# A change to a kernel

A Trainium2 kernel in raw Bass. Each change is traced through the code before it is run; then its result is given, and at the end why.

## The inputs

The reference program's inputs, by name, type and shape:

~~~text
x: float32 [4, 256, 256]
ctx_2048: float32 [4, 256, 256]
mask_Bx1xS2_ff0: float32 [4, 1, 256]
L0_attn_Wq_w: float32 [256, 256]
L0_attn_Wdkv_w: float32 [64, 256]
L0_attn_Wuk_w: float32 [256, 64]
L0_attn_Wuv_w: float32 [256, 64]
L0_attn_Wo_w: float32 [256, 256]
L0_ffn_w_gate_up: float32 [2048, 256]
L0_ffn_w_proj: float32 [256, 1024]
~~~

## The kernel

This version passes the check below. Parts that the changes do not touch are left out, as marked.

~~~python
from contextlib import ExitStack
import numpy as np
import concourse.bass as bass
from concourse import mybir
F32 = mybir.dt.float32
F32R = mybir.dt.float32r
BF16 = mybir.dt.bfloat16
I32 = mybir.dt.int32
U16 = mybir.dt.uint16
ALU = mybir.AluOpType
ACT = mybir.ActivationFunctionType
AX_X = mybir.AxisListType.X
P = 128
B, T, C = 4, 256, 256
HEADS, HS, NL = 16, 16, 64
HID = 1024
QB = T // P
NT = B * QB
CC = C // P
PARTS = 3
Q_PART = (0, 0, 0, 1, 1, 2)
ROWS = HS * len(Q_PART)
MROWS = 2
VW = 32
SCALE = float(HS) ** -0.5
MASK = -3.0e38
LN_EPS = 1e-5
RMS_EPS = float(np.finfo(np.float32).eps)
# ... lines 29 to 31 left out
MAGIC_MIN = 1.5 * 2.0 ** 14
EXPONENT, ONE_AND_HALF = 0x7F800000, 0x00400000
GROUP = 64
WCH = 512
NGU = 2 * HID // P * C // WCH
NWP = C // P * HID // WCH
NW = NGU + NWP
WG = WCH // GROUP
TERN = 257.0 / 512.0
PAIRS = HEADS // 2
NP_ = B * PAIRS
GROUPS = HEADS // 4
PTN = 5
HALF = 512
NJ = HID // P
RING = 3
HR = 3
FILLS = 12
def weight_steps():
    w = []
    for c in range(NW + 2):
        if c < NW:
            w += [("wA", c), ("wB", c), ("wC", c)]
        if 1 <= c <= NW:
            w.append(("wD", c - 1))
        if c >= 2:
            w.append(("wT", c - 2))
    return w
def steps():
    side = weight_steps()
    def some(n):
        taken = side[:n]
        del side[:n]
        return taken
    s = [("xT", 0), ("wqT",), ("wdT",), ("xT", 1), ("keT",), ("ckv", 0), ("proj", "q", 0), ("proj", "k", 0)]
    s += some(2) + [("xT", 2), ("ckv", 1), ("woT",)] + some(2) + [("proj", "q", 1), ("proj", "k", 1)]
    s += some(2) + [("veff",), ("xT", 3), ("ckv", 2), ("V", 0)] + some(2) + [("proj", "q", 2), ("proj", "k", 2)]
    s += some(2)
    fill = {1: [("ckv", 3)], 3: [("proj", "q", 3), ("proj", "k", 3)], 6: [("V", 1)], 8: [("V", 2)], 10: [("V", 3)]}
    for n in range(FILLS):
        s += [("S", 0, n)] + fill.get(n, []) + some(1)
    s += [("Ms", 0), ("M", 0), ("ctxmax",)] + some(4)
    for b in range(B):
        side += [("cq1", b), ("cq2", b), ("cq3", b)]
    fills = (3, 3, 2, 2, 2, 0, 0, 0)
    todo = {}
    def later(gp, *what):
        todo.setdefault(gp, []).extend(what)
    for gp in range(NP_ + 5):
        b, i = divmod(gp, PAIRS)
        s_steps = []
        if gp < NP_:
            s.append(("ST", gp))
            if b + 1 < B:
                n0 = sum(fills[:i])
                s_steps = [("S", b + 1, n) for n in range(n0, n0 + fills[i])]
        s += s_steps[:1] + some(1)
        if gp >= 3 and (gp - 3) % 2 == 0 and (gp - 3) // 2 < NP_ // 2:
            g = (gp - 3) // 2
            s.append(("PV", g))
            last = g == NP_ // 2 - 1
            later(gp + 1, ("YT", g), ("res", g))
            if g % GROUPS == GROUPS - 1:
                n = g // GROUPS
                if n < B - 1:
                    later(gp + 3, ("sta", n), ("rs", n))
                    later(gp + 5, ("nrm", n))
                    later(gp + 6, ("xb", n))
                else:
                    later(gp + 1, ("sta", n), ("rs", n), ("nrm", n), ("xb", n))
        s += s_steps[1:2] + some(0 if b + 1 < B and i < 5 else 2) + s_steps[2:]
        if b + 1 < B and i in (4, 5):
            s.append(("Ms" if i == 4 else "M", b + 1))
        s += todo.pop(gp, [])
    assert not side and not todo
    s.append(("amax",))
    s += [("q2", 0), ("tq", 0), ("q2", 1), ("xa", 0), ("rs2", 0), ("tq", 1), ("n2", 0), ("xa", 1), ("rs2", 1), ("tx", 0), ("n2", 1), ("tx", 1)]
    late = {0: [("q2a", 2)], 1: [("q2b", 2), ("q2c", 2)], 2: [("tq", 2), ("q2a", 3), ("q2b", 3)], 3: [("xa", 2), ("rs2", 2), ("q2c", 3)],
            4: [("n2", 2), ("tq", 3)], 5: [("tx", 2), ("xa", 3), ("rs2", 3)], 6: [("n2", 3)], 7: [("tx", 3)],
            NJ + 2: [("rms", 0)], NJ + 3: [("ln3a", 0)], NJ + 4: [("ln3b", 0), ("ln3a", 1)], NJ + 5: [("ln3b", 1), ("ln3a", 2)],
            NJ + 6: [("ln3b", 2), ("ln3a", 3)], NJ + 7: [("ln3b", 3)]}
    for u in range(2 * NJ + 2):
        if u < 2 * NJ:
            s.append(("gu", u))
        if u >= 2:
            s.append(("pr", u - 2))
        s += late.get(u, [])
    s += [("rms", 1)] + [("ln3a", n) for n in range(4, 8)] + [("ln3b", n) for n in range(4, 8)]
    return s
STEPS = steps()
def plan_banks():
    uses, last, full = {}, [None] * 8, [0] * 8
    ring_a = ring = 0
    for st in STEPS:
        kind = st[0]
        fulls = 2 if kind in ("PV", "ctxmax", "amax") else 1
        if kind in ("xT", "wqT", "wdT", "keT", "ckv", "proj", "woT", "veff", "V"):
            bank, ring_a = ring_a % 6, ring_a + 1
        elif kind in ("ctxmax", "S", "M", "wT", "amax", "tq", "xa", "tx"):
            bank, ring = 6 + ring % 2, ring + 1
        elif kind in ("ST", "gu"):
            bank = 2 * (st[1] % 2)
        elif kind == "PV":
            bank = 4 + st[1] % 2
        elif kind == "rms":
            bank = 0
        else:
            continue
        banks = [bank, bank + 1] if kind in ("ST", "gu") else [bank]
        before = [last[k] for k in banks if last[k]]
        uses[st] = {"bank": bank, "before": sorted(set(before), key=before.index),
                    "full": [full[bank] + n + 1 for n in range(fulls)]}
        for k in banks:
            last[k] = st
        full[bank] += fulls
    for half in range(2):
        banks = [4 + 2 * half, 5 + 2 * half]
        uses[("out", half)] = {"bank": banks[0], "before": [last[k] for k in banks]}
    return uses
USES = plan_banks()
def layer(nc, x, ctx_in, bias, wq, wdkv, wuk, wuv, wo, wgu, wp, out):
    with ExitStack() as stack:
        def sb(name, shape, dt=F32):
            return stack.enter_context(nc.sbuf_tensor(name, shape, dt))
        def sem(name):
            return stack.enter_context(nc.semaphore(name))
        bounce = {t: nc.dram_tensor(f"{t}_bounce", [B, PARTS, CC, P, T], BF16, kind="Internal").ap() for t in "qk"}
        x_tiles = x.rearrange("b (q p) c -> p (b q) c", p=P)
        out_tiles = out.rearrange("b (q p) c -> p (b q) c", p=P)
        with ExitStack() as first:
            def early(name, shape, dt=F32):
                return first.enter_context(nc.sbuf_tensor(name, shape, dt))
            wq_sb = early("wq_sb", [P, CC, C])
# ... lines 165 to 179 left out
        with ExitStack() as first:
            stacked = {t: first.enter_context(nc.sbuf_tensor(f"{t}_stacked", [ROWS + MROWS, RING, HEADS, T], BF16)) for t in "qk"}
# ... lines 182 to 186 left out
        h = sb("h", [P, 2, HALF])
        h_sq = sb("h_sq", [P, 2, HALF])
        sumsq = sb("sumsq", [P, 2, HALF])
        sb("rest_of_stacked", [P, (2 * HEADS * RING * T * 2 - 4 * (2 * CC * B * T + (2 * HR + 4 * 2) * HALF)) // 4])
        x_sb = sb("x_sb", [P, NT, C])
# ... lines 192 to 197 left out
        maskT_b = sb("maskT_b", [P, P], BF16)
        ones = sb("ones", [P, P])
        minus_half = sb("minus_half", [P, NT])
        xT = sb("xT", [P, CC, B * T])
# ... lines 202 to 233 left out
        wguT = sb("wguT", [P, CC, 2 * HID], F32R)
        wpT = sb("wpT", [P, NJ, C], F32R)
        silu_first = sb("silu_first", [P, 1])
        ms = sb("ms", [P, 2, 4])
        rrms = sb("rrms", [P, 2, 4])
        z3, y3 = z2, x1b
        psum = stack.enter_context(nc.psum_tensor("psum", [P, 8 * 512], F32))
        def bank(k, n=1):
            return psum[:, 512 * k:512 * (k + n)]
# ... lines 243 to 300 left out
        hlo_done = sem("hlo_done")
        hsq_done = sem("hsq_done")
        sumsq_done = sem("sumsq_done")
        ms_done = sem("ms_done")
        rrms_done = sem("rrms_done")
# ... lines 306 to 309 left out
        block = stack.enter_context(nc.Block())
        def when_full(eng, st, n=0):
            u = USES[st]
            eng.wait_ge(full[u["bank"]], u["full"][n])
            return u["bank"]
        def last_reader(st):
            kind, n = st[0], st[-1]
            if kind in evac:
                return evac[kind], n + 1 if len(st) > 1 else 1
            return {
                "proj": lambda: (part_lo, 2 * n + 1 + "qk".index(st[1])),
# ... lines 321 to 326 left out
                "wT": lambda: (wT_done, n + 1),
                "tq": lambda: (qxT_done, n + 1),
                "xa": lambda: (z2_done, n + 1),
                "tx": lambda: (x2lo_done, n + 1),
                "gu": lambda: (h_done, n + 1),
                "rms": lambda: (ms_done, n + 1),
            }[kind]()
        def take(eng, st):
            for before in USES[st]["before"]:
                eng.wait_ge(*last_reader(before))
            return USES[st]["bank"]
        tok = lambda b: slice(b * T, (b + 1) * T)
        @block.sync
        def _(sp):
# ... lines 341 to 349 left out
            for b in range(B):
                for n, t in enumerate("qk"):
                    sp.wait_ge(part_hi, 4 * b + 3 + n)
                    sp.wait_ge(part_third, 2 * b + 1 + n)
# ... lines 354 to 357 left out
                for t in "qk":
                    sp.wait_ge(bounced[t][b], 16)
                    rows = bounce[t][b].rearrange("n c p t -> n (c p t)").rearrange("n (s k) -> n s k", s=HS)
                    for part in range(PARTS):
                        first, n = Q_PART.index(part), Q_PART.count(part)
                        src = rows[0:n] if t == "k" else rows[part:part + 1].to_broadcast([n, HS, HEADS * T])
                        sp.dma_start(stacked[t][HS * first:HS * (first + n), b % RING].rearrange("r h t -> r (h t)"),
                                     src).then_inc(restacked[t][b], 16)
            for half in range(2):
                for i in range(4):
                    n = 4 * half + i
                    sp.wait_ge(y3_done, n + 1)
                    sp.dma_start(out_tiles[:, n, :], y3[:, n, :]).then_inc(stored, 16)
            sp.wait_ge(stored, 16 * NT)
        @block.gpsimd
        def _(pool):
            nc.gpsimd.memset(ident[:], 0.0).then_inc(const_raw, 1)
            pool.wait_ge(const_raw, 1)
            nc.gpsimd.affine_select(out=ident[:], in_=ident[:], compare_op=ALU.not_equal, fill=1.0, base=0,
                                    pattern=[[-1, P]], channel_multiplier=1).then_inc(ident_done, 1)
            nc.gpsimd.memset(ones_b, 1.0).then_inc(ones_b_done, 1)
            nc.gpsimd.memset(ident_b[:], 0.0).then_inc(const_raw, 1)
            nc.gpsimd.memset(mask_b[:], 0.0).then_inc(const_raw, 1)
            nc.gpsimd.memset(maskT_b[:], 0.0).then_inc(const_raw, 1)
            pool.wait_ge(const_raw, 4)
            nc.gpsimd.affine_select(out=ident_b[:], in_=ident_b[:], compare_op=ALU.not_equal, fill=1.0, base=0,
                                    pattern=[[-1, P]], channel_multiplier=1).then_inc(const_done, 1)
            nc.gpsimd.affine_select(out=mask_b[:], in_=mask_b[:], compare_op=ALU.is_ge, fill=MASK, base=0,
                                    pattern=[[-1, P]], channel_multiplier=1).then_inc(const_done, 1)
            nc.gpsimd.affine_select(out=maskT_b[:], in_=maskT_b[:], compare_op=ALU.is_ge, fill=MASK, base=0,
                                    pattern=[[1, P]], channel_multiplier=-1).then_inc(const_done, 1)
            nc.gpsimd.memset(ones[:], 1.0).then_inc(const_done, 1)
            nc.gpsimd.memset(minus_half[:], -0.5).then_inc(const_done, 1)
            pool.wait_ge(ld["x0"], 16)
            for n in range(2):
                half = slice(n * NGU // 2, (n + 1) * NGU // 2)
                nc.gpsimd.dma_start(w_sb[:, half, :].rearrange("p a n -> p (a n)").rearrange("p (r c) -> p r c", c=C),
                                    wgu[n * HID:(n + 1) * HID].rearrange("(r p) c -> p r c", p=P)).then_inc(ld[f"wgu{n}"], 16)
            nc.gpsimd.memset(v_aug[:], 0.0).then_inc(const_raw, 1)
            pool.wait_ge(const_raw, 5)
            nc.gpsimd.memset(v_aug[:, :, :, HS:HS + 1], 1.0).then_inc(v_cleared, 1)
            nc.gpsimd.dma_start(w_sb[:, NGU:NW, :].rearrange("p a n -> p (a n)").rearrange("p (r c) -> p r c", c=HID),
                                wp.rearrange("(r p) c -> p r c", p=P)).then_inc(ld["wp"], 16)
            n_rs, n_mv = [0], [0]
            def rsqrt_of(first, n):
                n_rs[0] += 1
                n_mv[0] += n
                pool.wait_ge(mv_done, n_mv[0])
                cols = slice(first, first + n)
                nc.gpsimd.tensor_scalar(var_eps[:, cols], meanvar[:, cols, 1], LN_EPS, None, ALU.add).then_inc(vare_done, 1)
                pool.wait_ge(vare_done, n_rs[0])
                nc.gpsimd.tensor_tensor(rstd[:, cols], var_eps[:, cols], minus_half[:, cols], ALU.pow).then_inc(rstd_done, 1)
            for st in STEPS:
                kind = st[0]
                if kind == "proj" and st[1] == "k":
                    b = st[2]
                    for n, t in enumerate("qk"):
                        pool.wait_ge(part_hi, 4 * b + 3 + n)
                        nc.gpsimd.tensor_tensor(parts[t][:, b % 2, 2].rearrange("p c t -> p (c t)"), rest[t][:],
                                                parts[t][:, b % 2, 1].rearrange("p c t -> p (c t)"), ALU.subtract).then_inc(part_third, 1)
                elif kind == "wB":
                    c = st[1]
                    pool.wait_ge(wsel_done, 2 * c + 1)
                    if c >= 2:
                        pool.wait_ge(wtern_done, c - 1)
                    nc.gpsimd.tensor_tensor(w_delta[:, c % 2], w_signed[:, c % 2], w_sb[:, c], ALU.subtract).then_inc(wdelta_done, 1)
                elif kind == "wC":
                    c = st[1]
                    pool.wait_ge(wdelta_done, c + 1)
                    nc.gpsimd.tensor_tensor(w_delta[:, c % 2], w_sb[:, c], w_delta[:, c % 2], ALU.add).then_inc(wback_done, 1)
                elif kind == "res":
                    g = st[1]
                    b, hg = divmod(g, GROUPS)
                    pool.wait_ge(y_done, g + 1)
                    part = (slice(None), slice(2 * b, 2 * b + 2), slice(4 * HS * hg, 4 * HS * (hg + 1)))
                    nc.gpsimd.tensor_tensor(y_sb[part], y_sb[part], x_sb[part], ALU.add).then_inc(resid_done, 1)
                elif kind in ("rs", "rs2"):
                    rsqrt_of(2 * st[1], 2)
                elif kind == "xb":
                    b = st[1]
                    two = slice(2 * b, 2 * b + 2)
                    pool.wait_ge(x1_done, 2 * b + 2)
                    if b == 0:
                        pool.wait_ge(ld["bias"], 16)
                    nc.gpsimd.tensor_tensor(x1b[:, two], x1[:, two],
                                            bias_sb[:, b:b + 1, :].to_broadcast([P, 2, C]), ALU.add).then_inc(x1b_done, 1)
                elif kind == "cq3":
                    b = st[1]
                    pool.wait_ge(minus_q_done, b + 1)
                    nc.gpsimd.tensor_scalar(qctx[:, b].rearrange("p c n -> p (c n)"), minus_q[:, b % 2], FP8_MAX, -FP8_MAX,
                                            ALU.min, ALU.max).then_inc(qctx_done, 1)
                elif kind == "pr":
                    half, j = divmod(st[1], NJ)
                    u = st[1]
                    pool.wait_ge(hsq_done, u + 1)
                    if j == 0:
                        nc.gpsimd.memset(sumsq[:, half], 0.0).then_inc(sumsq_done, 1)
                    pool.wait_ge(sumsq_done, u + half + 1)
                    nc.gpsimd.tensor_tensor(sumsq[:, half], sumsq[:, half], h_sq[:, u % 2], ALU.add).then_inc(sumsq_done, 1)
                elif kind == "rms":
                    half = st[1]
                    pool.wait_ge(ms_done, half + 1)
                    nc.gpsimd.tensor_tensor(rrms[:, half], ms[:, half], minus_half[:, 0:4], ALU.pow).then_inc(rrms_done, 1)
                elif kind == "ln3a":
                    rsqrt_of(st[1], 1)
        @block.scalar
        def _(act):
            act.dma_start(wq_sb[:], wq.rearrange("(o p) c -> p o c", p=P)).then_inc(ld["wq"], 16)
            act.dma_start(wuv_sb[:], wuv.rearrange("(o p) l -> p o l", p=P)).then_inc(ld["wuv"], 16)
            act.dma_start(wo_sb[:], wo.rearrange("(o p) c -> p o c", p=P)).then_inc(ld["wo"], 16)
            act.dma_start(bias_sb[:], bias.rearrange("b o n -> o b n").to_broadcast([P, B, C])).then_inc(ld["bias"], 16)
            def copy_out(st, dst, src, done):
                when_full(act, st)
                nc.scalar.activation(dst, src, ACT.Copy).then_inc(done, 1)
            def tail_of_unit(act, u):
                act.wait_ge(h_done, u + 1)
                if u >= HR:
                    act.wait_ge(proj_read, u - HR + 1)
                nc.scalar.activation(h_hi[:, u % HR], h[:, u % 2], ACT.Copy).then_inc(hhi_done, 1)
                if u >= 2:
                    act.wait_ge(sumsq_done, u - 1 + (u - 2) // NJ + 1)
                nc.scalar.activation(h_sq[:, u % 2], h[:, u % 2], ACT.Square).then_inc(hsq_done, 1)
            for st in STEPS:
                kind = st[0]
                k = USES[st]["bank"] if st in USES else None
                if kind == "xT":
                    copy_out(st, xT[:, :, tok(st[1])], bank(k).rearrange("p (c t) -> p c t", c=CC), evac["xT"])
                elif kind == "wqT":
                    copy_out(st, wqT[:].rearrange("p c (s h) -> p c s h", s=HS),
                             bank(k).rearrange("p (c h s) -> p c s h", c=CC, s=HS), evac["wqT"])
                elif kind == "woT":
                    copy_out(st, woT[:].rearrange("p c o -> p (c o)"), bank(k), evac["woT"])
                elif kind == "keT":
                    copy_out(st, keT[:].rearrange("p (s h) -> p s h", s=HS), bank(k)[0:NL, 0:C].rearrange("p (h s) -> p s h", s=HS), evac["keT"])
                elif kind == "veff":
                    copy_out(st, veff[:], bank(k)[0:NL, 0:C], evac["veff"])
                elif kind == "V":
                    b = st[1]
                    act.wait_ge(v_cleared, 1)
                    copy_out(st, v_aug[:, 2 * b:2 * b + 2, :, 0:HS],
                             bank(k).rearrange("p (t h d) -> p t h d", t=QB, d=HS), evac["V"])
                elif kind == "proj" and st[1] == "k":
                    b = st[2]
                    for t in "qk":
                        when_full(act, ("proj", t, b))
                        if b >= 2:
                            act.wait_ge(bounced[t][b - 2], 16)
                        src = bank(USES[("proj", t, b)]["bank"])
                        nc.scalar.activation(parts[t][:, b % 2, 0].rearrange("p c t -> p (c t)"), src, ACT.Copy).then_inc(part_hi, 1)
                    for t in "qk":
                        act.wait_ge(part_lo, 2 * b + 1 + "qk".index(t))
                        nc.scalar.activation(parts[t][:, b % 2, 1].rearrange("p c t -> p (c t)"), rest[t][:], ACT.Copy).then_inc(part_hi, 1)
                elif kind == "M":
                    b = st[1]
                    when_full(act, st)
                    src = bank(k)[0:MROWS * HEADS, :].bitcast(BF16)[:, 0:T]
                    nc.scalar.activation(negT[:, b], src, ACT.Copy).then_inc(negT_done, 1)
                    act.wait_ge(negT_done, b + 1)
                    act.dma_start(stacked["q"][ROWS:ROWS + MROWS, b % RING], negT[:, b]).then_inc(neg_rows[b], 16)
                elif kind == "ST":
                    gp = st[1]
                    when_full(act, st)
                    if gp >= PTN:
                        g = (gp - PTN) // 2
                        act.wait_ge(full[USES[("PV", g)]["bank"]], USES[("PV", g)]["full"][0])
                    nc.scalar.activation(probs[:, gp % PTN], bank(k, 2)[:, 0:6 * P], ACT.Exp, scale=SCALE)\
                        .then_inc(exp_done, 1)
                elif kind == "PV":
                    g = st[1]
                    when_full(act, st, 0)
                    if g >= 2:
                        act.wait_ge(full[USES[("PV", g - 2)]["bank"]], USES[("PV", g - 2)]["full"][1])
                    nc.scalar.activation(yT_sb[:, g % 2], bank(k)[:, 0:T], ACT.Copy).then_inc(yT_done, 1)
                elif kind == "wT":
                    c = st[1]
                    when_full(act, st)
                    src = bank(k).bitcast(BF16)[:, 0:WCH]
                    if c < NGU:
                        dst = wguT[:, :, 2 * c * P:2 * (c + 1) * P].rearrange("p c (r n) -> p r c n", r=2)
                        src = src.rearrange("p (r c n) -> p r c n", r=2, c=CC)
                    else:
                        d, j0 = (c - NGU) // 2, 4 * ((c - NGU) % 2)
                        dst = wpT[:, j0:j0 + 4, d * P:(d + 1) * P]
                        src = src.rearrange("p (j n) -> p j n", j=4)
                    nc.scalar.activation(dst, src, ACT.Copy).then_inc(wT_done, 1)
                elif kind == "amax":
                    act.wait_ge(exp_done, NP_)
                    act.wait_ge(const_done, 5)
                    nc.scalar.activation(silu_first[:], ones[:, 0:1], ACT.Silu).then_inc(silu_ready, 1)
                elif kind in ("cq1", "q2", "q2a"):
                    n, b = (st[1], st[1]) if kind == "cq1" else (B + st[1], st[1])
                    which = 0 if kind == "cq1" else 1
                    src = ctx_sb[:, b] if kind == "cq1" else x1[:, 2 * b:2 * b + 2]
                    act.wait_ge(scale_step, 5 * which + 5)
                    if n >= 2:
# ... lines 553 to 556 left out
                elif kind == "tx":
                    b = st[1]
                    when_full(act, st)
                    nc.scalar.activation(x2hi[:, :, tok(b)], bank(k).rearrange("p (c t) -> p c t", c=CC), ACT.Copy).then_inc(x2hi_done, 1)
                elif kind == "gu":
                    u = st[1]
                    when_full(act, st)
                    if u >= 2:
                        act.wait_ge(h_done, u - 1)
                    nc.scalar.activation(gate[:, u % 2], bank(k), ACT.Silu).then_inc(gate_done, 1)
                    if u >= 1:
                        tail_of_unit(act, u - 1)
                    if u == 2 * NJ - 1:
                        tail_of_unit(act, u)
        @block.vector
        def _(dve):
            def copy_out(st, dst, src, done):
                when_full(dve, st)
                nc.vector.tensor_copy(dst, src).then_inc(done, 1)
            def statistics(first, count, z, done, of_done):
                dve.wait_ge(done, of_done)
                for n in range(first, first + count):
                    ins = nc.vector.bn_stats(stats[:, n, :], z[:, n, :])
                    ins.then_inc(stats_done, 1)
                bn["stats"] += count
                dve.wait_ge(stats_done, bn["stats"])
                for n in range(first, first + count):
                    nc.vector.bn_aggr(meanvar[:, n, :], stats[:, n, :]).then_inc(mv_done, 1)
                bn["mv"] += count
            def normalise(first, count, dst, z, done):
                bn["rstd"] += 1
                dve.wait_ge(rstd_done, bn["rstd"])
                for n in range(first, first + count):
                    nc.vector.tensor_scalar(dst[:, n, :], z[:, n, :], meanvar[:, n, 0:1], rstd[:, n:n + 1],
                                            ALU.subtract, ALU.mult).then_inc(done, 1)
            def scales(which, st):
                k = when_full(dve, st, 0)
                nc.vector.tensor_reduce(amax_row[0:1, which:which + 1], bank(k)[0:1, 0:P], AX_X, ALU.max).then_inc(amax_row_done, 1)
                when_full(dve, st, 1)
                q = [quant[:, which, n:n + 1] for n in range(5)]
                n = 5 * which
# ... lines 598 to 606 left out
            def magic_of(n):
                dve.wait_ge(scaled_done, 2 * n + 1)
                if n >= 2:
                    dve.wait_ge(minus_q_done, n - 1)
                nc.vector.tensor_scalar(magic[:, n % 2].bitcast(I32), scaled[:, n % 2, 1].bitcast(I32), EXPONENT, ONE_AND_HALF,
                                        ALU.bitwise_and, ALU.bitwise_or).then_inc(magic_done, 1)
            def shift_by(n):
                dve.wait_ge(scaled_done, 2 * n + 2)
                dve.wait_ge(magic_done, n + 1)
                nc.vector.scalar_tensor_tensor(out=shifted[:, n % 2], in0=magic[:, n % 2], scalar=MAGIC_MIN, in1=scaled[:, n % 2, 0],
                                               op0=ALU.max, op1=ALU.add).then_inc(shift_done, 1)
            def round_fp8(n):
                dve.wait_ge(shift_done, n + 1)
                if n >= 2:
                    if n - 2 < B:
                        dve.wait_ge(qctx_done, n - 1)
                    else:
                        when_full(dve, ("tq", n - 2 - B))
                nc.vector.scalar_tensor_tensor(out=minus_q[:, n % 2], in0=magic[:, n % 2], scalar=MAGIC_MIN, in1=shifted[:, n % 2],
                                               op0=ALU.max, op1=ALU.subtract).then_inc(minus_q_done, 1)
            def low_part(u):
                dve.wait_ge(hhi_done, u + 1)
                if u >= HR:
                    dve.wait_ge(proj_read, u - HR + 1)
                nc.vector.tensor_tensor(h_lo[:, u % HR], h[:, u % 2], h_hi[:, u % HR].bitcast(F32), ALU.subtract).then_inc(hlo_done, 1)
# ... lines 632 to 634 left out
            for st in STEPS:
                kind = st[0]
                k = USES[st]["bank"] if st in USES else None
                if kind == "wdT":
                    copy_out(st, wdT[:].rearrange("p c l -> p (c l)"), bank(k)[:, 0:CC * NL], evac["wdT"])
                elif kind == "ckv":
                    copy_out(st, ckvT[:, tok(st[1])], bank(k)[0:NL, 0:T], evac["ckv"])
                elif kind == "ctxmax":
                    dve.wait_ge(ld["ctx"], 16)
                    nc.vector.tensor_reduce(amax1[:, 0:1], ctx_sb[:].rearrange("p b c n -> p (b c n)"), AX_X, ALU.max,
                                            apply_absolute_value=True).then_inc(amax1_done, 1)
                    scales(0, st)
                elif kind == "proj" and st[1] == "k":
# ... lines 648 to 653 left out
                        nc.vector.tensor_tensor(rest[t][:], bank(USES[pst]["bank"]),
                                                          parts[t][:, b % 2, 0].rearrange("p c t -> p (c t)"), ALU.subtract)\
                            .then_inc(part_lo, 1)
                elif kind == "S":
# ... lines 658 to 660 left out
                    nc.vector.tensor_reduce(neg_max[:, b, qb, h0:h0 + nh], bank(k).rearrange("p (h t) -> p h t", h=nh),
                                                      AX_X, ALU.max, negate=True).then_inc(max_done, 1)
                elif kind == "Ms":
                    b = st[1]
# ... lines 665 to 686 left out
                elif kind == "nrm":
# ... lines 688 to 690 left out
                    nc.vector.tensor_reduce(amax4[:, b:b + 1], x1[:, 2 * b:2 * b + 2, :].rearrange("p t c -> p (t c)"), AX_X, ALU.max,
                                            apply_absolute_value=True).then_inc(amax_done, 1)
                elif kind == "wA":
                    c = st[1]
                    dve.wait_ge(ld[f"wgu{2 * c // NGU}"] if c < NGU else ld["wp"], 16)
                    if c >= 2:
                        dve.wait_ge(wsel_done, 2 * c - 2)
                    nc.vector.tensor_scalar(w_abs[:, c % 2].bitcast(U16), w_sb[:, c].bitcast(U16), 0x7FFF, None,
                                            ALU.bitwise_and).then_inc(wabs_done, 1)
                    dve.wait_ge(wabs_done, c + 1)
                    nc.vector.tensor_reduce(w_sum[:, c % 2], grouped(w_abs[:, c % 2]), AX_X, ALU.add).then_inc(wsum_done, 1)
                    dve.wait_ge(wsum_done, c + 1)
                    nc.vector.tensor_scalar(w_scale[:, c % 2], w_sum[:, c % 2], 1.0 / GROUP, 1e-8, ALU.mult, ALU.max).then_inc(wscale_done, 1)
# ... lines 704 to 746 left out
                elif kind == "xa":
# ... lines 748 to 751 left out
                    nc.vector.scalar_tensor_tensor(out=z2[:, 2 * b:2 * b + 2, :].rearrange("p t c -> p (t c)"), in0=bank(k),
                                                             scalar=inv[:, 0:1], in1=x1b[:, 2 * b:2 * b + 2, :].rearrange("p t c -> p (t c)"),
                                                             op0=ALU.mult, op1=ALU.add).then_inc(z2_done, 1)
                    statistics(2 * b, 2, z2, z2_done, b + 1)
                elif kind == "n2":
# ... lines 757 to 762 left out
                elif kind == "gu":
                    u = st[1]
                    dve.wait_ge(gate_done, u + 1)
                    if u >= 2:
                        dve.wait_ge(hsq_done, u - 1)
                        dve.wait_ge(hlo_done, u - 1)
                    nc.vector.tensor_tensor(h[:, u % 2], gate[:, u % 2], bank(k + 1), ALU.mult).then_inc(h_done, 1)
# ... lines 770 to 778 left out
                elif kind == "ln3a":
# ... lines 780 to 782 left out
                    if i == 0:
                        dve.wait_ge(proj_read, NJ * (half + 1))
                        dve.wait_ge(rrms_done, half + 1)
                    nc.vector.scalar_tensor_tensor(out=z3[:, n, :], in0=o[:, C * i:C * (i + 1)], scalar=rrms[:, half, i:i + 1],
                                                   in1=x2[:, n, :], op0=ALU.mult, op1=ALU.add).then_inc(z3_done, 1)
                    statistics(n, 1, z3, z3_done, n + 1)
                elif kind == "ln3b":
                    normalise(st[1], 1, y3, z3, y3_done)
        @block.tensor
        def _(pe):
            pe.wait_ge(ident_done, 1)
            hi_lo = (x2hi, x2lo)
            def full_up(ins, st, n=0):
                ins.then_inc(full[USES[st]["bank"]], 1)
            for st in STEPS:
# ... lines 798 to 831 left out
                elif kind == "ckv":
# ... lines 833 to 835 left out
                    for c in range(CC):
                        ins = nc.tensor.matmul(bank(k)[0:NL, 0:T], wdT[:, c, :], xT[:, c, tok(b)], start=(c == 0), stop=(c == CC - 1))
                    full_up(ins, st)
                elif kind == "proj":
                    t, b = st[1], st[2]
                    for m in range(CC):
                        o = bank(k)[:, m * T:(m + 1) * T]
                        if t == "q":
                            pe.wait_ge(evac["wqT"], 1)
                            for c in range(CC):
                                ins = nc.tensor.matmul(o, wqT[:, c, m * P:(m + 1) * P], xT[:, c, tok(b)], start=(c == 0), stop=(c == CC - 1))
                        else:
                            pe.wait_ge(evac["keT"], 1)
                            pe.wait_ge(evac["ckv"], b + 1)
                            ins = nc.tensor.matmul(o, keT[:, m * P:(m + 1) * P], ckvT[:, tok(b)], start=True, stop=True)
                    full_up(ins, st)
                elif kind == "V":
# ... lines 853 to 855 left out
                    for t in range(QB):
                        ins = nc.tensor.matmul(bank(k)[:, t * C:(t + 1) * C], ckvT[:, b * T + t * P:b * T + (t + 1) * P], veff[:],
                                               start=True, stop=True)
                    full_up(ins, st)
                elif kind in ("ctxmax", "amax"):
                    which = int(kind == "amax")
                    pe.wait_ge(const_done, 5)
                    pe.wait_ge(amax1_done, which + 1)
                    full_up(nc.tensor.matmul(bank(k)[0:1, 0:P], amax1[:, which:which + 1], ident[:], start=True, stop=True), st)
                    pe.wait_ge(amax_row_done, which + 1)
                    full_up(nc.tensor.matmul(bank(k)[:, 256:257], ones[0:1, :], amax_row[0:1, which:which + 1], start=True, stop=True), st)
                elif kind == "S":
                    b, n = st[1], st[2]
                    qb, h0, nh = (1, 2 * n, 2) if n < 8 else (0, 4 * (n - 8), 4)
                    keys = (qb + 1) * P
                    if n == 0:
# ... lines 872 to 874 left out
                    for i in range(nh):
                        nc.tensor.matmul(bank(k)[:, i * keys:(i + 1) * keys], stacked["q"][0:ROWS, b % RING, h0 + i, qb * P:(qb + 1) * P],
                                         stacked["k"][0:ROWS, b % RING, h0 + i, 0:keys], start=(i == 0), stop=False, skip_group_check=True)
                    diag = bank(k).rearrange("p (h t) -> p h t", h=nh)[:, :, qb * P:(qb + 1) * P]
                    full_up(nc.tensor.matmul(diag, ident_b[:], mask_b[:].rearrange("p (o t) -> p o t", o=1).to_broadcast([P, nh, P]),
                                             start=False, stop=True, skip_group_check=True), st)
                elif kind == "M":
                    b = st[1]
                    pe.wait_ge(neg_split, 2 * b + 2)
                    for qb in range(QB):
                        ins = nc.tensor.transpose(bank(k)[0:MROWS * HEADS, :].bitcast(BF16)[:, qb * P:(qb + 1) * P],
                                                  neg_parts[:, b, qb].rearrange("p r h -> p (r h)"), ident_b[:])
                    full_up(ins, st)
                elif kind == "ST":
                    gp = st[1]
                    b, i = divmod(gp, PAIRS)
                    if gp == 0:
                        pe.wait_ge(k_ones, 16 * MROWS)
# ... lines 893 to 898 left out
                    for col, lhs, rhs in ((0, key(a, 0), qry(a, 1, 2)), (1, key(a, 0), qry(a, 0, 1)), (2, key(a, 1), qry(a, 1, 2)),
                                          (3, key(c, 1), qry(c, 1, 2)), (4, key(c, 0), qry(c, 0, 2))):
                        nc.tensor.matmul(s[:, col * P:(6 if col == 4 else col + 1) * P], lhs, rhs, start=(col in (0, 4)), stop=False,
                                         skip_group_check=True)
                    for c0, c1 in ((1, 4), (4, 5)):
                        ins = nc.tensor.matmul(s[:, c0 * P:c1 * P].rearrange("p (n q) -> p n q", q=P), ident_b[:],
                                               maskT_b[:].rearrange("p (o q) -> p o q", o=1).to_broadcast([P, c1 - c0, P]),
                                               start=False, stop=True, skip_group_check=True)
                    full_up(ins, st)
                elif kind == "PV":
                    g = st[1]
                    b, hg = divmod(g, GROUPS)
                    if hg == 0:
                        pe.wait_ge(evac["V"], b + 1)
                    pe.wait_ge(exp_done, 2 * g + 2)
                    for kb, qb in ((0, 0), (0, 1), (1, 1)):
                        for i in range(4):
                            pt = probs[:, (2 * g + i // 2) % PTN]
                            col = {0: {(0, 1): 0, (0, 0): 1, (1, 1): 2}, 1: {(1, 1): 3, (0, 0): 4, (0, 1): 5}}[i % 2][(kb, qb)]
                            ins = nc.tensor.matmul(bank(k)[VW * i:VW * (i + 1), qb * P:(qb + 1) * P],
                                                   v_aug[:, 2 * b + kb, 4 * hg + i, :], pt[:, col * P:(col + 1) * P],
                                                   start=(kb == 0 and qb == 0), stop=(kb == qb), skip_group_check=True)
                    full_up(ins, st)
                elif kind == "YT":
# ... lines 923 to 925 left out
                    for t in range(QB):
                        ins = nc.tensor.transpose(bank(kk)[:, T + t * P:T + (t + 1) * P], yT_sb[:, g % 2, t * P:(t + 1) * P], ident[:])
                    full_up(ins, ("PV", g))
                elif kind == "wT":
# ... lines 930 to 932 left out
                    for n in range(WCH // P):
                        ins = nc.tensor.transpose(bank(k).bitcast(BF16)[:, n * P:(n + 1) * P], w_sb[:, c, n * P:(n + 1) * P], ident_b[:])
                    full_up(ins, st)
                elif kind == "tq":
                    b = st[1]
                    pe.wait_ge(minus_q_done, B + b + 1)
                    for c in range(CC):
                        for t in range(QB):
                            ins = nc.tensor.transpose(bank(k).bitcast(BF16)[:, c * T + t * P:c * T + (t + 1) * P],
                                                      minus_q[:, b % 2, t * C + c * P:t * C + (c + 1) * P], ident_b[:])
                    full_up(ins, st)
                elif kind == "xa":
                    b = st[1]
                    pe.wait_ge(qxT_done, b + 1)
                    pe.wait_ge(qctx_done, B)
                    for t in range(QB):
                        for c in range(CC):
                            ins = nc.tensor.matmul(bank(k)[:, t * C:(t + 1) * C], qxT[:, b % 2, c, t * P:(t + 1) * P], qctx[:, b, c, :],
                                                   start=(c == 0), stop=(c == CC - 1))
                    full_up(ins, st)
                elif kind == "tx":
                    b = st[1]
                    pe.wait_ge(x2_done, 2 * b + 2)
                    for c in range(CC):
                        for t in range(QB):
                            ins = nc.tensor.transpose(bank(k)[:, c * T + t * P:c * T + (t + 1) * P],
                                                      x2[:, 2 * b + t, c * P:(c + 1) * P], ident[:])
                    full_up(ins, st)
                elif kind == "gu":
                    half, j = divmod(st[1], NJ)
                    cols = slice(half * HALF, (half + 1) * HALF)
                    if j == 0:
                        pe.wait_ge(wT_done, NW)
                        pe.wait_ge(x2lo_done, 2 * half + 2)
                    for up in range(2):
                        rows = slice(up * HID + j * P, up * HID + (j + 1) * P)
                        for c in range(CC):
                            for n, part in enumerate(hi_lo):
                                ins = nc.tensor.matmul(bank(k + up), wguT[:, c, rows], part[:, c, cols],
                                                       start=(c == 0 and n == 0), stop=(c == CC - 1 and n == 1))
                    full_up(ins, st)
                elif kind == "pr":
                    u = st[1]
                    half, j = divmod(u, NJ)
                    o_use = ("out", half)
                    if j == 0:
                        take(pe, o_use)
                    o = bank(USES[o_use]["bank"], 2)
                    pe.wait_ge(hhi_done, u + 1)
                    pe.wait_ge(hlo_done, u + 1)
                    for i in range(4):
                        for n, part in enumerate((h_hi, h_lo)):
                            ins = nc.tensor.matmul(o[:, C * i:C * (i + 1)], part[:, u % HR, i * P:(i + 1) * P], wpT[:, j, :],
                                                   start=(j == 0 and n == 0 and i % 2 == 0), stop=(j == NJ - 1 and n == 1),
                                                   skip_group_check=True)
                    ins.then_inc(proj_read, 1)
                elif kind == "rms":
                    half = st[1]
                    pe.wait_ge(sumsq_done, NJ * (half + 1) + half + 1)
                    for i in range(4):
                        ins = nc.tensor.matmul(bank(k)[:, i:i + 1], sumsq[:, half, i * P:(i + 1) * P], ones[:, 0:1], start=True, stop=True)
                    full_up(ins, st)
_INS = ("x", "ctx_2048", "mask_Bx1xS2_ff0", "L0_attn_Wq_w", "L0_attn_Wdkv_w", "L0_attn_Wuk_w", "L0_attn_Wuv_w",
        "L0_attn_Wo_w", "L0_ffn_w_gate_up", "L0_ffn_w_proj")
def kernel(**inputs):
    import concourse.bacc as bacc
    from concourse.bass_utils import run_bass_kernel_spmd
    nc = bacc.Bacc("TRN2", target_bir_lowering=False, num_devices=1)
    arrays, args = {}, []
    for name in _INS:
        a = np.ascontiguousarray(inputs[name])
        arrays[f"in_{name}"] = a
        args.append(nc.dram_tensor(f"in_{name}", a.shape, mybir.dt.from_np(a.dtype), kind="ExternalInput").ap())
    args.append(nc.dram_tensor("out_0", (B, T, C), F32, kind="ExternalOutput").ap())
    layer(nc, *args)
    r = run_bass_kernel_spmd(nc, [arrays], core_ids=[0])
    return r.results[0]["out_0"]
~~~

## The check

Each version is built for the chip and then run in the instruction-level simulator with its race detector on. The run must end, and the outputs must be finite and agree with the reference within bounds. A version can fail by a data race, a semaphore race, a deadlock, NaN or inf, wrong values, a read of memory that it has not written, or a refusal by the build. The simulator fills memory that was never written with NaN and refuses most reads of bytes that still belong to an earlier tile.

## Change 1, to the kernel above

~~~diff
--- before.py
+++ after.py
@@ -106,17 +106,20 @@
     assert not side and not todo
     s.append(("amax",))
     s += [("q2", 0), ("tq", 0), ("q2", 1), ("xa", 0), ("rs2", 0), ("tq", 1), ("n2", 0), ("xa", 1), ("rs2", 1), ("tx", 0), ("n2", 1), ("tx", 1)]
-    late = {0: [("q2a", 2)], 1: [("q2b", 2), ("q2c", 2)], 2: [("tq", 2), ("q2a", 3), ("q2b", 3)], 3: [("xa", 2), ("rs2", 2), ("q2c", 3)],
+    late = {0: [("q2a", 2), ("q2b", 2)], 1: [("q2c", 2), ("q2a", 3)], 2: [("tq", 2), ("q2b", 3)], 3: [("xa", 2), ("rs2", 2), ("q2c", 3)],
             4: [("n2", 2), ("tq", 3)], 5: [("tx", 2), ("xa", 3), ("rs2", 3)], 6: [("n2", 3)], 7: [("tx", 3)],
             NJ + 2: [("rms", 0)], NJ + 3: [("ln3a", 0)], NJ + 4: [("ln3b", 0), ("ln3a", 1)], NJ + 5: [("ln3b", 1), ("ln3a", 2)],
             NJ + 6: [("ln3b", 2), ("ln3a", 3)], NJ + 7: [("ln3b", 3)]}
     for u in range(2 * NJ + 2):
         if u < 2 * NJ:
             s.append(("gu", u))
+        s += late.get(u, []) if u <= NJ else []
+        if u == 2 * NJ + 1:
+            s.append(("rms", 1))
         if u >= 2:
             s.append(("pr", u - 2))
-        s += late.get(u, [])
-    s += [("rms", 1)] + [("ln3a", n) for n in range(4, 8)] + [("ln3b", n) for n in range(4, 8)]
+        s += late.get(u, []) if u > NJ else []
+    s += [("ln3a", n) for n in range(4, 8)] + [("ln3b", n) for n in range(4, 8)]
     return s
 STEPS = steps()
 def plan_banks():
~~~

### Trace

1. Hunks, in order.
 - `late` 0 to 2: `("q2b", 2)` moves from u=1 to u=0, `("q2a", 3)` from u=2 to u=1. This touches scaled, magic, shifted and minus_q.
 - Loop: for u <= NJ (8), `late` steps now precede `("pr", u - 2)`; later ones stay behind it. This touches tq/xa/tx on banks 6/7, rs2, and sumsq.
 - `("rms", 1)` moves from after the loop to u=17, ahead of `("pr", 15)`. This touches bank 0, sumsq_done, ms_done and rrms_done.
 - The tail after the loop loses `("rms", 1)`.

2. Quantising order. Does n=7 overwrite something of n=5 too early? `magic_of(7)` waits minus_q_done 6, which is the rounding of n=5. `round_fp8(7)` waits for `("tq", 1)`, issued before the loop. For n=6, magic waits minus_q_done 5 and rounding waits for tq 0. The ACT waits of q2a are partly left out. The relative order of a, b, c within each n is kept, and `("q2c", 2)` still precedes `("q2c", 3)`, so minus_q_done counts in order. Its consumer, PE tq 2 at u=2, waits B+2+1=7, given by q2c 2 at u=1. Nothing blocks there.

3. Late before pr on PE. Can a late step wait on something that needs the delayed pr?
 - u=3: xa 2 waits qxT_done 3, from tq 2 at u=2. DVE reaches gu 3 needing hsq_done 2 and hlo_done 2, which are units 0 and 1. Unit 1 is below HR=3, so it needs no proj_read.
 - u=5: tx 2 waits x2_done 6, from n2 2 at u=4. DVE gu 4 needs hsq_done 3, from `tail_of_unit(2)`, which waits sumsq_done 2 (memset plus pr 0, Pool u=2).
 - u=7: tx 3 waits x2_done 8, from n2 at u=6. A low part of unit 5 needs proj_read 3, that is pr 2, issued by PE at u=4.
 These close through pr steps issued in earlier units.

4. Same question on Pool. At u=3, rs2 2 waits mv_done from DVE xa 2, now ahead of pr 1. ACT needs pr 1 only in tail(3): `act.wait_ge(sumsq_done, u - 1 + ...)` gives 3, at gu 4. The gate for gu 4 is issued before that tail, and xa 2 at u=3 does not need it. At u=5, rs2 3 precedes pr 3; DVE gu 5 needs hsq_done 4, tail(3), which pr 1 already served. No cycle.

5. Bank plan. `STEPS` drives `plan_banks`, so uses are recomputed. pr takes no entry there; ("out", 1) takes banks 6/7 with last users among the ring, tx 3 at u=7, before pr 8 at u=10. rms 1 takes bank 0, whose last user is gu 14; its reader wait is h_done 15. The gu 15 banks are 2/3. The data side of this move is covered.

6. The moved rms 1 on PE. It runs `pe.wait_ge(sumsq_done, NJ * (half + 1) + half + 1)`: 8·2+1+1 = 18. Who supplies 18? Only Pool's pr branch: 16 adds plus a memset at pr 0 and pr 8, total 18. The eighteenth is the add of pr 15. PE alone could wait here harmlessly, since Pool's add needs hsq_done 16 from ACT, not PE's pr 15.

7. Pool walks the same `STEPS`. Up to u=16 it has done pr 0 to 14: 15 adds and 2 memsets, sumsq_done 17. At u=17 it meets rms 1 first: `pool.wait_ge(ms_done, half + 1)`, ms_done >= 2. Can ms_done reach 2 otherwise? The DVE lines that increment it are left out. `last_reader` names `"rms": lambda: (ms_done, n + 1)`, so the n+1 increment marks the read of rms n's PSUM result. rms 0 gives 1; the second stands for the read of bank 0 after PE's rms 1.

8. Closing the loop. Pool waits ms_done 2; DVE waits for PE's rms 1 matmuls; PE waits sumsq_done 18 with 17 present; the missing add sits behind Pool's wait in its own stream. The old order had pr 15 before rms 1, so Pool delivered 18 first. rms 0 shows the contrast: at u=10 its late entry follows pr 8, after pr 7 at u=9, and PE's wait of 9 is already supplied (8 adds, 1 memset).

9. Could an increment from elsewhere rescue it? `sumsq_done` is incremented in no other printed branch; ACT only waits on it, and its last tail, unit 15, asks 14+1+1=16, satisfied by 17. So ACT finishes and three engines stay stuck; sync never gets its last four y3_done values.

10. Forecast. The quantising and late reorderings appear sound. The rms/pr swap forms a three-engine cycle on every schedule. The only unseen link is the DVE rms branch, whose role the ms_done entry of `last_reader` fixes. A deadlock is expected, with no earlier fault found.

Verdict before the run: it deadlocks (chance of passing: 3 in 100).

### Result

The version deadlocked.

~~~text
DeadlockException: Deadlock detected!
simulate(): machine quiescent with 23 timeline(s) still parked — deadlock:
  Core 0: PE waits for PL, PL waits for DVE, DVE waits for PE.
  Core 0: PE is stuck at I-3034 (Matmult, kernel.py:996): sumsq_done (Sem203) is 17 and must be >= 18. PL I-390 (TensorTensor, kernel.py:459) would add 1, but comes 2 instructions after I-387, where PL is stuck.
  Core 0: PL is stuck at I-387 (TensorTensor, kernel.py:463): ms_done (Sem204) is 1 and must be >= 2. DVE I-1589 (TensorScalarPtr, kernel.py:780) would add 1, but DVE is stuck at it.
  Core 0: DVE is stuck at I-1589 (TensorScalarPtr, kernel.py:780): bank0_full (Sem100) is 30 and must be >= 31. PE I-3037 (Matmult, kernel.py:996) would add 1, but comes 3 instructions after I-3034, where PE is stuck.
  Core 0: SP is stuck at I-128 (DMACopy, kernel.py:373): y3_done (Sem207) is 4 an
~~~

## Trying a fix

Step 8 found this cycle: PE lacks the 18th `sumsq_done`, Pool lacks `ms_done` 2, DVE lacks `bank0_full` 31. Pool's `rms` work must follow its `pr` 15; doing it at `ln3a` leaves PE's moved `("rms", 1)` ahead of `("pr", 15)`.

~~~diff
--- before.py
+++ after.py
@@ -458,9 +458,9 @@
                     pool.wait_ge(sumsq_done, u + half + 1)
                     nc.gpsimd.tensor_tensor(sumsq[:, half], sumsq[:, half], h_sq[:, u % 2], ALU.add).then_inc(sumsq_done, 1)
-                elif kind == "rms":
-                    half = st[1]
-                    pool.wait_ge(ms_done, half + 1)
-                    nc.gpsimd.tensor_tensor(rrms[:, half], ms[:, half], minus_half[:, 0:4], ALU.pow).then_inc(rrms_done, 1)
                 elif kind == "ln3a":
+                    half, i = divmod(st[1], 4)
+                    if i == 0:
+                        pool.wait_ge(ms_done, half + 1)
+                        nc.gpsimd.tensor_tensor(rrms[:, half], ms[:, half], minus_half[:, 0:4], ALU.pow).then_inc(rrms_done, 1)
                     rsqrt_of(st[1], 1)
         @block.scalar
~~~

Pool now reaches `pr` 15 without waiting on `ms_done`, so its add supplies 18 and PE's `rms` 1 can run. `rrms` still precedes `rsqrt_of` for `ln3a` 0 and 4, whose DVE steps need it. Half 0 moves behind Pool's `pr` 9, which needs only `hsq_done` 10 and its own earlier add. The remaining risk is a left-out DVE line or a race after the old stopping point; it seems small. Chance of passing: 93 in 100.

The patched version passed the check.

The pass confirms that, with Pool's `rrms` work placed at `ln3a`, PE's `("rms", 1)` can stay ahead of `("pr", 15)`. Pool does still wait on `ms_done` before `pr` 15: at `ln3a` 0 it waits for 1, which `rms` 0 supplies. What it no longer waits for there is `ms_done` 2. The pass is not evidence for a chip, where the patched version was not run. The patch cures the cycle and keeps all of the change, but gives up Pool's early `rms` 0, which now follows `pr` 9; no run tested that move alone. `STEPS`, with `("rms", 1)` behind `("pr", 15)`, is another place to mend.

## Why change 1 failed

The deciding rule follows from the code, since each engine executes its own stream in order: a wait cannot be met by an increment queued behind an instruction that depends on that wait. Before the change, the place of `("pr", 15)` ahead of `("rms", 1)` in `STEPS` protected these lines. A chip would hang too. The Trainium skill's page "Debugging Trainium Hangs" lists an unsatisfiable set of semaphore waits as a cause.

The trace in hindsight. Steps 6 to 8 decided it and hold. Step 7 inferred the left-out DVE branch from `last_reader`, and the message confirms that inference. Step 9's missing last four outputs fit the `y3_done` value in the message. Steps 2 to 4 rested partly on left-out DVE and ACT lines for the quantising steps; the patched version keeps the new `late` entries for u = 0 to 2 and their place before pr up to NJ, and it passes, so those doubts close for the check. The trace named no second fault, and none showed once the cycle was gone.

To carry over. When a step moves in a schedule list that several engines walk, count for each engine the increments supplied before the moved step, and check that no wait in it needs an increment queued behind an instruction that depends, directly or through other engines, on that same wait. A wait for an increment that another engine issues later in its own stream is harmless if that engine can reach it without the waiting engine.
